# A change to a kernel

A Trainium2 kernel in raw Bass for eight cores. Each change is traced through the code before it is run; then its result is given, and at the end why.

## The inputs

From the reference program:

~~~python
kernel_name = 'mk_recurrent_d1_jaxref_1024_2796e7'
def setup_inputs(seed: int = 0):
    np.random.seed(seed)
    _w = jnp.asarray
    def _L0_attn_setup():
        import jax, jax.numpy as jnp
        import numpy as np
        PALACE_N = 64
        PALACE_BLOCK = 8
        def _palace_base():
            pid = jnp.arange(PALACE_N) // PALACE_BLOCK
            intra = pid[:, None] == pid[None, :]
            return jnp.where(intra, 1.0, 0.5).astype(jnp.float32)
        def _get_mask(T, inter_palace_weight):
            base = _palace_base()
            ii = jnp.arange(T) % PALACE_N
            base_T = base[ii[:, None], ii[None, :]]
            intra = (base_T == 1.0).astype(jnp.float32)
            inter = (base_T < 1.0).astype(jnp.float32)
            return intra + jax.nn.sigmoid(inter_palace_weight) * inter
        key = jax.random.key(seed)
        ks = jax.random.split(key, 5)
        B, T, D = (4, 2048, 1024)
        x = jax.random.normal(ks[0], (B, T, D), dtype=jnp.float32)
        s = 1.0 / np.sqrt(D)
        Wq = jax.random.normal(ks[1], (D, D), dtype=jnp.float32) * s
        Wk = jax.random.normal(ks[2], (D, D), dtype=jnp.float32) * s
        Wv = jax.random.normal(ks[3], (D, D), dtype=jnp.float32) * s
        inter_palace_weight = jnp.float32(0.1)
        return {'x': x, 'Wq': Wq, 'Wk': Wk, 'Wv': Wv, 'inter_palace_weight': inter_palace_weight}
    _L0_attn_in = _L0_attn_setup()
    def _L0_ffn_setup():
        import jax, jax.numpy as jnp
        import numpy as np
        EPS = 1e-05
        def _quantize(W):
            gamma = jnp.mean(jnp.abs(W))
            return jnp.clip(jnp.round(W / (gamma + EPS)), -1.0, 1.0)
        key = jax.random.key(seed)
        k_x, k_w1, k_b1, k_w2, k_b2 = jax.random.split(key, 5)
        n_embd = 1024
        d_ff = 4 * n_embd
        B, S = (4, 4096)
        bound1 = 1.0 / np.sqrt(n_embd)
        bound2 = 1.0 / np.sqrt(d_ff)
        x = jax.random.normal(k_x, (B, S, n_embd), dtype=jnp.float32)
        W1 = jax.random.uniform(k_w1, (d_ff, n_embd), jnp.float32, -bound1, bound1)
        b1 = jax.random.uniform(k_b1, (d_ff,), jnp.float32, -bound1, bound1)
        W2 = jax.random.uniform(k_w2, (n_embd, d_ff), jnp.float32, -bound2, bound2)
        b2 = jax.random.uniform(k_b2, (n_embd,), jnp.float32, -bound2, bound2)
        return {'x': x, 'W1': W1, 'b1': b1, 'W2': W2, 'b2': b2}
    _L0_ffn_in = _L0_ffn_setup()
    _d = {
        "L0_attn_x": _L0_attn_in["x"],
        "L0_attn_Wq": _L0_attn_in["Wq"],
        "L0_attn_Wk": _L0_attn_in["Wk"],
        "L0_attn_Wv": _L0_attn_in["Wv"],
        "L0_attn_inter_palace_weight": _L0_attn_in["inter_palace_weight"],
        "L0_ffn_W1": _L0_ffn_in["W1"],
        "L0_ffn_b1": _L0_ffn_in["b1"],
        "L0_ffn_W2": _L0_ffn_in["W2"],
        "L0_ffn_b2": _L0_ffn_in["b2"],
    }
    _x0 = _d["L0_attn_x"]
    _d["L0_attn_x"] = jax.random.normal(jax.random.fold_in(jax.random.key(seed), 1), (8, 2048, 1024), dtype=_x0.dtype)
    del _x0
    return _d
~~~

## The kernel

This version passes the check below. Parts that the changes do not touch are left out, as marked.

~~~python
import contextlib
import numpy as np
import concourse.bass as bass
import concourse.mybir as mybir
from concourse.bass_utils import run_bass_kernel_spmd
F32 = mybir.dt.float32
BF16 = mybir.dt.bfloat16
AF = mybir.ActivationFunctionType
ALU = mybir.AluOpType
AX = mybir.AxisListType
T, D, F = 2048, 1024, 4096
H, HD = 16, 64
HP = H // 2
DC = D // 128
KC = T // 128
TS = T // 512
NQ = 4
FCQ = F // NQ // 128
NITP = HP * TS
NGR = NITP * KC // 2
NGAM = F * D // (128 * 2048)
ARENA = 209152
XR = 8
PR = 11
TR = 5
NRAW = 8
QR = 3
SR = 2
GR = 3
HR = 3
EARLY = 5
NWARM = 12
KX = 13
ER = 8
RR = 20
PRE = [("K", 0, 0), ("Q", 0), ("K", 0, 1), ("K", 0, 2)]
PRE_AT = dict(zip((7, 9, 11, 14), PRE))
FFN = []
for _q in range(NQ):
    FFN += [("F1", _q, fc, ts) for fc in range(FCQ) for ts in range(TS)]
    FFN += [("F2", _q, dc, ts) for dc in range(DC) for ts in range(TS)]
F_OF = {u: i for i, u in enumerate(FFN)}
THR_SLOT = (25, 65)
FFN_FROM = 29
NVIS = NGR // 4
def build_slots():
    slot = [None] * NGR
    for i in range(1, NITP):
        slot[8 * i - (6 if i <= 6 else 10)] = ("Q", i)
    for hp in range(1, HP):
        for ts, back in enumerate((17, 15, 12, 9)):
            assert slot[32 * hp - back] is None
            slot[32 * hp - back] = ("K", hp, ts)
    for k in range(2):
        assert slot[THR_SLOT[k]] is None
        slot[THR_SLOT[k]] = ("THR", k)
    free = [g for g in range(NGR) if slot[g] is None]
    vs = [("V0", KX), ("K", 0, TS - 1)] + [("V0", tc) for tc in range(KX + 1, KC)] + [("V", tc) for tc in range(KC)]
    fs = list(FFN)
    for g in free:
        if vs:
            slot[g] = vs.pop(0)
        elif g >= FFN_FROM:
            slot[g] = fs.pop(0)
    return slot, fs
SLOT, TAIL = build_slots()
UNITS = PRE + [u for u in SLOT if u is not None] + TAIL
NPRE = len(PRE)
NATT = len(UNITS) - len(TAIL)
U_OF = {u: i for i, u in enumerate(UNITS)}
LASTF2 = [("F2", NQ - 1, dc, ts) for dc in range(DC) for ts in range(TS)]
IN_PE = {u for n, u in enumerate(LASTF2) if n % 2 == 1 or n >= len(LASTF2) - 2}
def den_turn(v):
    return v < 2 * NRAW or (v % 2 == 0 and v // 2 > NRAW)
def plan_banks():
    bank, before = {}, {}
    for i, u in enumerate(PRE):
        bank[u], before[u] = 6 + i % 2, PRE[i - 2] if i >= 2 else None
    free = [(5, None), (bank[PRE[-2]], PRE[-2]), (bank[PRE[-1]], PRE[-1])]
    for g in range(NGR + 1):
        if g < NGR and SLOT[g] is not None:
            bank[SLOT[g]], before[SLOT[g]] = free.pop(0)
        if g >= 2 and SLOT[g - 2] is not None:
            free.append((bank[SLOT[g - 2]], SLOT[g - 2]))
        if g == NGR:
            free.append((bank[SLOT[g - 1]], SLOT[g - 1]))
        if g >= 4 and g % 4 == 0 and den_turn(g // 4 - 1):
            d = ("DEN", g // 4 - 1)
            bank[d], before[d] = free.pop(0)
            free.append((bank[d], d))
    d = ("DEN", NVIS)
    bank[d], before[d] = free.pop(0)
    free.append((bank[d], d))
    last = dict(free)
    for n, u in enumerate(TAIL):
        bank[u], before[u] = n % 8, TAIL[n - 8] if n >= 8 else last.get(n)
    return bank, before
BANK, BEFORE = plan_banks()
ON_ACT = {u for u in TAIL if u[0] == "F1"} | {u for u in PRE if u[0] == "K"} | IN_PE | {("Q", i) for i in range(NRAW + 2, NITP)}
EV_AT = {}
# ... lines 101 to 103 left out
    EV_AT[_u] = _n[_u in ON_ACT]
NQZ = len(FFN) // 4
LOOP_OF = {SLOT[g]: g + 2 for g in range(NGR) if SLOT[g] is not None}
THR_EV = [LOOP_OF["THR", k] for k in range(2)]
# ... lines 108 to 126 left out
QZ_AT, NQZ_ATT = plan_quantising()
def room(g):
    left = 56 if g >= 4 and g % 4 == 0 else 21
    if g >= 2 and SLOT[g - 2] is not None:
        left -= 14 if SLOT[g - 2][0] == "Q" else 7
    if g >= 8 and g % 8 == 0:
        left -= 18
    if g >= 8 and g % 8 == 6:
        left -= 10
    for n, part in QZ_AT.get(g, []):
        left -= 13 if part else 7
    return max(left, 0)
GAM_AT = {}
# ... lines 140 to 147 left out
AHEAD = NQZ - 7
def quant_after(f):
    if f % 4 == 1 and NQZ_ATT <= f // 4 + 2 < AHEAD:
        return f // 4 + 2
    if f % 4 == 3 and 4 * (AHEAD - 8) <= f < 4 * (AHEAD - 1):
        return AHEAD + f // 4 - (AHEAD - 8)
    return None
QZ_ORDER = list(range(NQZ_ATT)) + [quant_after(F_OF[u]) for u in TAIL if quant_after(F_OF[u]) is not None]
assert sorted(QZ_ORDER) == list(range(NQZ))
QZ_POS = {n: i for i, n in enumerate(QZ_ORDER)}
STAGE = []
# ... lines 159 to 166 left out
def perm_for(t):
    pid = (np.arange(t) % 64) // 8
    return np.argsort(pid, kind="stable")
def build_nc():
    nc = bass.Bass("TRN2", target_bir_lowering=False)
    xP = nc.dram_tensor("xP", [T, D], F32, kind="ExternalInput").ap()
    xT = nc.dram_tensor("xT", [D, T], F32, kind="ExternalInput").ap()
    wqd = nc.dram_tensor("wqb", [HP * 128, DC * 128], F32, kind="ExternalInput").ap()
    wkd = nc.dram_tensor("wkb", [HP * 128, DC * 128], F32, kind="ExternalInput").ap()
    wvd = nc.dram_tensor("wvb", [2 * 128, DC * 512], F32, kind="ExternalInput").ap()
    w1d = nc.dram_tensor("w1b", [F, D], F32, kind="ExternalInput").ap()
    w2d = nc.dram_tensor("w2b", [F, D], F32, kind="ExternalInput").ap()
    b1d = nc.dram_tensor("b1r", [128, F // 128], F32, kind="ExternalInput").ap()
    b2d = nc.dram_tensor("b2r", [128, DC], F32, kind="ExternalInput").ap()
    ipwd = nc.dram_tensor("ipw", [128, 1], F32, kind="ExternalInput").ap()
    idd = nc.dram_tensor("ident", [128, 128], BF16, kind="ExternalInput").ap()
    outT = nc.dram_tensor("outT", [D, T], F32, kind="ExternalOutput").ap()
    arena = nc.alloc_sbuf_tensor("arena", [128, ARENA], mybir.dt.uint8).ap()
    def at(off, cols, dtype):
        return arena[0:128, off:off + cols * (2 if dtype == BF16 else 4)].bitcast(dtype)
    vt = at(2 * T, HP * KC * 128, BF16)
    s_of = [at(2 * T * p, T, BF16) for p in range(HP)]
    o = 2 * T + 2 * HP * KC * 128
    o_xn = o
    xn = at(o, DC * T, BF16)
# ... lines 192 to 210 left out
    xr = [at(o_xr + 2048 * i if i < 4 else o_xn + 2048 * (i - 4), 512, F32) for i in range(RR)]
# ... lines 212 to 214 left out
    ot = [at(o_att + 2048 * i, 512, F32) for i in range(ER)]
    cb = [at(o_att + 2048 * (ER + i), 512, F32) for i in range(3)]
    gb = [at(o_att + 2048 * (ER + 3) + 1024 * i, 512, BF16) for i in range(2)]
# ... lines 218 to 234 left out
    ident = at(o, 128, BF16)
# ... lines 236 to 258 left out
    ltab = at(o, 1, F32)
    o += 32
    assert o <= ARENA, o
    PS = nc.alloc_psum_tensor("PS", [128, 4096], F32).ap()
    PSh = PS.bitcast(BF16)
    def bank(i):
        return PS[:, 512 * i:512 * (i + 1)]
    def gam_buffer(i):
        return (0, 3, 4, 1, 2, 5)[i % (GR + HR)] if i < NGAM else (i - NGAM) % GR
    GAM_IN = [[i for i in range(2 * NGAM) if gam_buffer(i) == r] for r in range(GR + HR)]
    def gam_turn(i):
        return GAM_IN[gam_buffer(i)].index(i)
    def turned(tc):
        b = 4 if tc == KC - 1 else tc % 2
        return PSh[:, 1024 * b:1024 * (b + 1)]
    def ternary(n):
        return wz[n % QR] if n < AHEAD else wa[n - AHEAD]
    def v_heads(half, kc):
        return vt.rearrange("p (h k c) -> p h k c", h=HP, k=KC)[:, 4 * half:4 * half + 4, kc, :]
    def t_at(g):
        return g - 8 * NRAW + 1
    def den_end(itp):
        return 8 * min(itp + 1, NRAW) + max(itp + 1 - NRAW, 0)
    def rcp_end(itp):
        return 2 * min(itp + 1, NRAW) + max(itp + 1 - NRAW, 0)
    def sums_in(g):
        return tt[(g // 4 % 3, 4, 3, 4)[g % 4]]
    es = contextlib.ExitStack()
    def sem(name):
        return es.enter_context(nc.semaphore(name))
# ... lines 289 to 295 left out
    d_xr = [sem(f"d_xr{i}") for i in range(RR)]
    d_out = [sem(f"d_out{i}") for i in range(ER)]
    p_tr, p_v, p_h, p_u = sem("p_tr"), sem("p_v"), sem("p_h"), sem("p_u")
    p_s, p_pv, p_d = sem("p_s"), sem("p_pv"), sem("p_d")
    a_sg, a_lnv, a_rs, a_xn, a_v = sem("a_sg"), sem("a_lnv"), sem("a_rs"), sem("a_xn"), sem("a_v")
    a_exp, a_ln, a_rc, a_u = sem("a_exp"), sem("a_ln"), sem("a_rc"), sem("a_u")
    a_n, a_dh = sem("a_n"), sem("a_dh")
    v_c, v_sg, v_st, v_mv, v_xh = sem("v_c"), sem("v_sg"), sem("v_st"), sem("v_mv"), sem("v_xh")
    v_u, v_s, v_t = sem("v_u"), sem("v_s"), sem("v_t")
    v_f, v_e, v_x, v_dc, v_d, v_rc = sem("v_f"), sem("v_e"), sem("v_x"), sem("v_dc"), sem("v_d"), sem("v_rc")
    v_gam, v_gs, v_thr, v_lt, v_qz = sem("v_gam"), sem("v_gs"), sem("v_thr"), sem("v_lt"), sem("v_qz")
    v_cb, v_o, a_si = sem("v_cb"), sem("v_o"), sem("a_si")
    def wait_out_of_psum(e, units):
        on_v = [EV_AT[u] for u in units if u not in ON_ACT]
        on_a = [EV_AT[u] for u in units if u in ON_ACT]
        if on_v:
            e.wait_ge(v_u, max(on_v))
        if on_a:
            e.wait_ge(a_u, max(on_a))
    def wait_bank(e, owner):
        if owner is None:
            return
        if owner[0] != "DEN":
            wait_out_of_psum(e, [owner])
        elif owner[1] >= 2 * NRAW:
            e.wait_ge(a_ln, owner[1] // 2)
        elif owner[1] % 2 == 0:
            e.wait_ge(a_dh, owner[1] // 2 + 1)
        else:
            e.wait_ge(v_dc, 2 * (owner[1] // 2) + 1)
    def sync_program(e):
        def weights_to_sum(i):
            src = (w1d if i < NGAM else w2d)[256 * (i % NGAM):256 * (i % NGAM + 1), :]
            r, turn = gam_buffer(i), gam_turn(i)
            if turn >= 1:
                e.wait_ge(v_gam, 2 * (GAM_IN[r][turn - 1] + 1))
            e.dma_start(out=gam[r][:], in_=src.rearrange("(b p) n -> p b n", p=128)).then_inc(d_gam[r], 16)
        for tc in range(KC):
            if tc == 2:
                e.wait_ge(d_w0[0], 16)
# ... lines 336 to 340 left out
            if tc == 0:
                e.dma_start(out=ident[:], in_=idd[:]).then_inc(d_id, 16)
            if tc == XR + 1:
                e.dma_start(out=ipwt[:], in_=ipwd[:]).then_inc(d_ipw, 16)
        weights_to_sum(0)
        for i in range(1, EARLY):
            e.wait_ge(v_xh, 8 + 2 * i)
            weights_to_sum(i)
        e.wait_ge(p_tr, KC)
        weights_to_sum(EARLY)
        e.dma_start(out=b1r[:], in_=b1d[:]).then_inc(d_b1, 16)
# ... lines 352 to 364 left out
    def gpsimd_program(e):
# ... lines 366 to 374 left out
        for hp in range(1, HP):
            e.wait_ge(p_u, U_OF[("K", hp - 1, TS - 1)] + 1)
            e.dma_start(out=wk[:], in_=wkd[hp * 128:(hp + 1) * 128, :]).then_inc(d_wk, 16)
            e.wait_ge(p_u, U_OF[("Q", hp * TS - 1)] + 1)
            e.dma_start(out=wq[:], in_=wqd[hp * 128:(hp + 1) * 128, :]).then_inc(d_wq, 16)
        e.wait_ge(v_s, NITP)
        for i, u in enumerate(LASTF2):
            dc, ts = u[2], u[3]
            if i == 4:
                e.wait_ge(p_u, U_OF[("F1", NQ - 1, FCQ - 1, TS - 1)] + 1)
            if i >= RR:
                e.wait_ge(v_o, i - RR + 1)
            e.dma_start(out=xr[i % RR][:], in_=xT[dc * 128:(dc + 1) * 128, ts * 512:(ts + 1) * 512]
                        ).then_inc(d_xr[i % RR], 16)
    def tensor_program(e):
        def begin(u):
            wait_bank(e, BEFORE[u])
            if u[0] == "V0":
                e.wait_ge(a_xn, u[1] + 1)
            elif u == ("K", 0, TS - 1):
                e.wait_ge(a_xn, KC)
            elif u[0] == "K" and u[2] == 0:
                e.wait_ge(d_wk, 16 * (u[1] + 1))
            elif u[0] == "Q" and u[1] % TS == 0:
                e.wait_ge(d_wq, 16 * (u[1] // TS + 1))
            elif u[0] == "V" and u[1] == 0:
                e.wait_ge(d_wv1, 16)
            elif u[0] == "THR":
                e.wait_ge(v_gs, u[1] + 1)
            elif u[0] == "F1" and u[3] == 0:
                e.wait_ge(v_qz, QZ_POS[F_OF[u] // 4] + 1)
            elif u[0] == "F2":
                qi, dc, ts = u[1], u[2], u[3]
                if ts == 0:
                    e.wait_ge(v_qz, QZ_POS[F_OF[u] // 4] + 1)
                if dc == 0:
                    wait_out_of_psum(e, [("F1", qi, fc, ts) for fc in range(FCQ)])
                if u in IN_PE:
                    wait_out_of_psum(e, [("F2", qi - 1, dc, ts)])
        def stationary(u, c):
            if u[0] in ("V0", "V"):
                return xn[:, c * T + u[1] * 128:c * T + (u[1] + 1) * 128]
            w = {"K": wk, "Q": wq}[u[0]] if u[0] in ("K", "Q") else ternary(F_OF[u] // 4)
            return w[:, c * 128:(c + 1) * 128]
        def moving(u, c):
            if u[0] in ("V0", "V"):
                return wv[u[0] == "V"][:, c * 512:(c + 1) * 512]
            ts = u[1] % TS if u[0] == "Q" else u[-1]
            return (h if u[0] == "F2" else xn)[:, c * T + ts * 512:c * T + (ts + 1) * 512]
        def unit(u):
            begin(u)
            out = bank(BANK[u])
            last = u in IN_PE
            if last:
                dc, ts = u[2], u[3]
                e.matmul(out, ident[:], y[:, dc * T + ts * 512:dc * T + (ts + 1) * 512],
                         start=True, stop=False)
            for c in range(8):
                mm = e.matmul(out, stationary(u, c), moving(u, c),
                              start=(c == 0 and not last), stop=(c == 7))
            mm.then_inc(p_u, 1)
        def row_half(u, hh, c):
            rows = slice(64 * hh, 64 * hh + 64)
            out = bank(BANK[u])
            if u[0] == "THR":
                if c == 7 * hh:
                    mm = e.matmul(out[:, 0:1], onesf[rows, :], gsum[u[1]][rows, :],
                                  start=(hh == 0), stop=(hh == 1), tile_position=(64 * hh, 0))
                    mm.then_inc(p_u if hh == 1 else p_h, 1)
                return
            mm = e.matmul(out, stationary(u, c)[rows, :], moving(u, c)[rows, :],
                          start=(hh == 0 and c == 0), stop=(hh == 1 and c == 7), tile_position=(64 * hh, 0))
            if hh == 0 and c == 7:
                mm.then_inc(p_h, 1)
            if hh == 1 and c == 7:
                mm.then_inc(p_u, 1)
        def slot(g, part):
            upper = SLOT[g] if g < NGR else None
            lower = SLOT[g - 1] if 1 <= g <= NGR else None
            older = SLOT[g - 2] if g >= 2 else None
            for i in range(4 * part, 4 * part + 4):
                if upper is not None:
                    if i == 0:
                        begin(upper)
                    row_half(upper, 0, i)
                if i == 0 and older is not None:
                    row_half(older, 1, 7)
                if i >= 1 and lower is not None:
                    if i == 1:
                        e.wait_ge(p_h, U_OF[lower] - NPRE + 1)
                    row_half(lower, 1, i - 1)
        def transposes(tc):
            e.wait_ge(v_xh, tc + 1)
            if tc >= 2:
                e.wait_ge(a_xn, tc - 1)
            for c in range(DC):
                mm = e.transpose(turned(tc)[:, 128 * c:128 * (c + 1)],
                                 xh[tc % 4][:, c * 128:(c + 1) * 128], ident[:])
            mm.then_inc(p_tr, 1)
        def keep_clock(n):
            for i in range(n):
                e.matmul(bank(4), tt[1][:, 0:128], tt[1][:, 512:1024], start=True, stop=True)
        def v_first(tc):
            e.wait_ge(a_xn, tc + 1)
            if tc >= 2:
                e.wait_ge(a_v, tc - 1)
            for c in range(DC):
                if tc == 0 and c % 2 == 0:
                    e.wait_ge(d_w0[c // 2], 16)
                mm = e.matmul(bank(2 + tc % 2), xn[:, c * T + tc * 128:c * T + (tc + 1) * 128],
                              wv[0][:, c * 512:(c + 1) * 512], start=(c == 0), stop=(c == DC - 1))
            mm.then_inc(p_v, 1)
        def scores(gi):
            itp, kc = gi // KC, gi % KC
            hp, qs, j = itp // TS, itp % TS, kc // 2
            if gi == 0:
                e.wait_ge(a_v, KX)
            if gi == 1:
                e.wait_ge(a_xn, KC - 1)
            if kc == 0:
                wait_out_of_psum(e, [("Q", itp)])
            if kc % 4 == 0 and qs == 0:
                wait_out_of_psum(e, [("K", hp, kc // 4)])
            if gi >= 2:
                e.wait_ge(a_exp, gi - 1)
            for hh in range(2):
                rows = slice(64 * hh, 64 * hh + 64)
                if j // 2 == qs:
                    rhs = qb[itp % 2].rearrange("p (b s c) -> p b s c", b=2, s=2)[rows, :, j % 2, :]
                else:
                    rhs = qb[itp % 2][rows, 256:768]
                mm = e.matmul(bank(2 - 2 * (kc % 2) + hh), kb[hp % 2][rows, kc * 128:(kc + 1) * 128], rhs,
                              start=True, stop=True, tile_position=(64 * hh, 0))
            mm.then_inc(p_s, 1)
        e.wait_ge(v_c, 4)
        e.wait_ge(d_id, 16)
        for tc in range(KC):
# ... lines 512 to 516 left out
            if tc < 3:
                v_first(tc)
                keep_clock(4)
            if 4 <= tc <= KX:
                v_first(tc - 1)
            if tc in PRE_AT:
                unit(PRE_AT[tc])
        def pv(v, chunks):
            itp = v // 2
            hp = itp // TS
            for gi in chunks:
                kc = gi % KC
                if kc == 0 and itp >= 1:
                    e.wait_ge(a_n, itp)
                if gi == 0:
                    e.wait_ge(a_xn, KC)
                if gi == NGR:
                    wait_out_of_psum(e, [("V", tc) for tc in range(KC)])
                e.wait_ge(a_exp, gi + 1)
                if KX <= gi < KC:
                    wait_out_of_psum(e, [("V0", gi)])
                for q in range(4):
                    col = 128 * (hp * KC + kc) + 32 * q
                    mm = e.matmul(bank(4)[32 * q:32 * q + 32, :], vt[:, col:col + 32],
                                  pt[gi % PR][:, 512 * (q // 2):512 * (q // 2) + 512],
                                  start=(kc == 0), stop=(kc == KC - 1), tile_position=(0, 32 * q))
                mm.then_inc(p_pv, 1)
        def den(v):
            out = bank(BANK["DEN", v])
            wait_bank(e, BEFORE["DEN", v])
            if v < 2 * NRAW:
                for i in range(4):
                    for q in range(4):
                        mm = e.matmul(out[32 * q:32 * q + 32, :], ones32[:],
                                      pt[(8 * v + 2 * i + q // 2) % PR][:, 512 * (q % 2):512 * (q % 2) + 512],
                                      start=(i == 0), stop=(i == 3), tile_position=(0, 32 * q))
                    mm.then_inc(p_d, 1)
            else:
                e.wait_ge(v_x, v // 2 - NRAW)
                for q in range(4):
                    mm = e.matmul(out[32 * q:32 * q + 32, :], ones32[:],
                                  sums_in(4 * (v - 2))[:, 512 * (q // 2):512 * (q // 2) + 512],
                                  start=True, stop=True, tile_position=(0, 32 * q))
                mm.then_inc(p_d, 1)
        def visit(v):
            pv(v, range(8 * v, 8 * v + 4))
            if den_turn(v):
                den(v)
            pv(v, range(8 * v + 4, 8 * v + 8))
        for g in range(NGR):
            if g >= 1:
                scores(2 * g)
            if g >= 5 and g % 4 == 1:
                visit(g // 4 - 1)
            if g >= 1:
                slot(g - 1, 1)
            scores(2 * g + 1)
            slot(g, 0)
        slot(NGR - 1, 1)
        slot(NGR, 0)
        slot(NGR, 1)
        slot(NGR + 1, 0)
        visit(NVIS - 1)
        den(NVIS)
        for n, u in enumerate(TAIL):
            if n == 0:
                e.wait_ge(a_exp, NITP * KC)
            if n == 4:
                e.wait_ge(a_n, NITP)
            unit(u)
    def scalar_program(e):
        def to_xn(tc):
            e.wait_ge(p_tr, tc + 1)
            e.activation(out=xn.rearrange("p (c t) -> p c t", c=DC)[:, :, tc * 128:(tc + 1) * 128],
                         in_=turned(tc).rearrange("p (c t) -> p c t", c=DC),
                         func=AF.Copy).then_inc(a_xn, 1)
        def to_vt(tc):
            e.wait_ge(p_v, tc + 1)
            e.activation(out=v_heads(0, tc), in_=bank(2 + tc % 2).rearrange("p (h c) -> p h c", h=4),
                         func=AF.Copy).then_inc(a_v, 1)
        def exps(gi):
            b = 1024 - 1024 * (gi % 2)
            e.wait_ge(p_s, gi + 1)
            if gi >= PR:
                e.wait_ge(p_pv, gi - PR + 1)
                old = (gi - PR) // 2
                if old < 8 * NRAW:
                    e.wait_ge(p_d, old + 1)
                else:
                    e.wait_ge(v_t, t_at(old))
            e.activation(out=pt[gi % PR][:], in_=PS[:, b:b + 1024], func=AF.Exp,
                         scale=0.125, bias=-4.0).then_inc(a_exp, 1)
        e.wait_ge(v_c, 1)
        e.activation(out=ltab[:], in_=epsT[:], func=AF.Ln)
        def inverse_deviation(tc):
            e.wait_ge(v_mv, tc + 1)
            e.activation(out=lnv[tc % 2][:], in_=bmv[tc % 4][:, 1:2], func=AF.Ln,
                         bias=epsT[:, 0:1]).then_inc(a_lnv, 1)
            e.wait_ge(a_lnv, tc + 1)
            if tc >= 4:
                e.wait_ge(v_xh, tc - 3)
            e.activation(out=rsd[tc % 4][:], in_=lnv[tc % 2][:], func=AF.Exp, scale=-0.5).then_inc(a_rs, 1)
        def keys(u):
            e.wait_ge(p_u, U_OF[u] + 1)
            e.activation(out=kb[0][:, 512 * u[2]:512 * u[2] + 512], in_=bank(BANK[u]), func=AF.Copy).then_inc(a_u, 1)
        for tc in range(3):
            inverse_deviation(tc)
            to_xn(tc)
        to_vt(0)
        inverse_deviation(3)
        for tc in range(3, KC):
            if tc + 1 < KC:
                inverse_deviation(tc + 1)
            if tc >= 4:
                to_xn(tc - 1)
            if tc < KX + 2:
                to_vt(tc - 2)
            if tc == XR:
                e.wait_ge(d_ipw, 16)
                e.activation(out=sge[:], in_=ipwt[:], func=AF.Exp, scale=-1.0).then_inc(a_sg, 1)
            if tc - 1 in PRE_AT and PRE_AT[tc - 1][0] == "K":
                keys(PRE_AT[tc - 1])
        exps(0)
        to_xn(KC - 1)
        def ln_den(itp):
            if itp < NRAW:
                e.wait_ge(v_d, itp + 1)
                e.activation(out=lnd[0:64, :], in_=lnd[0:64, :], func=AF.Ln).then_inc(a_ln, 1)
            else:
                e.wait_ge(p_d, den_end(itp))
                e.wait_ge(a_rc, rcp_end(itp - 1))
                e.activation(out=lnd[:], in_=bank(BANK["DEN", 2 * itp + 2]), func=AF.Ln).then_inc(a_ln, 1)
        def recip(itp):
            e.wait_ge(a_ln, itp + 1)
            if itp >= 1:
                e.wait_ge(v_s, itp)
            if itp < NRAW:
                for hh in range(2):
                    e.activation(out=rcp[64 * hh:64 * hh + 32, :], in_=lnd[32 * hh:32 * hh + 32, :], func=AF.Exp,
                                 scale=-1.0).then_inc(a_rc, 1)
            else:
                e.activation(out=rcp[:], in_=lnd[:], func=AF.Exp, scale=-1.0).then_inc(a_rc, 1)
        def queries(itp):
            src = bank(BANK["Q", itp])
            e.wait_ge(p_u, U_OF["Q", itp] + 1)
            e.wait_ge(p_s, (itp - 1) * KC)
            e.activation(out=qb[itp % 2][:, 256:768], in_=src, func=AF.Copy, scale=sig[:, 0:1])
            e.activation(out=qb[itp % 2].rearrange("p (a c) -> p a c", a=4)[:, 0:4:3, :],
                         in_=src.rearrange("p (a c) -> p a c", a=2), func=AF.Copy).then_inc(a_u, 1)
        def numerators(itp):
            e.wait_ge(p_pv, (itp + 1) * KC)
            if itp >= 2:
                e.wait_ge(v_s, itp - 1)
            e.activation(out=un[itp % 2][:], in_=bank(4), func=AF.Copy).then_inc(a_n, 1)
        def first_half_den(itp):
            e.wait_ge(p_d, 8 * itp + 4)
            if itp >= 1:
                e.wait_ge(v_d, itp)
            e.activation(out=dh[:], in_=bank(BANK["DEN", 2 * itp]), func=AF.Copy).then_inc(a_dh, 1)
        for gi in range(2 * NGR):
            if gi >= 1:
# ... lines 678 to 691 left out
        def send(n):
            dc, ts = LASTF2[n][2], LASTF2[n][3]
            e.wait_ge(v_o, n + 1)
            e.dma_start(out=outT[dc * 128:(dc + 1) * 128, ts * 512:(ts + 1) * 512],
                        in_=ot[n % ER][:]).then_inc(d_out[n % ER], 16)
        e.wait_ge(d_b1, 16)
        for u in TAIL:
            if u[0] == "F1":
                qi, fc, ts = u[1], u[2], u[3]
                e.wait_ge(p_u, U_OF[u] + 1)
                e.activation(out=h[:, fc * T + ts * 512:fc * T + (ts + 1) * 512], in_=bank(BANK[u]),
                             func=AF.Relu, bias=b1r[:, qi * FCQ + fc:qi * FCQ + fc + 1]).then_inc(a_u, 1)
            elif u in LASTF2:
                n = LASTF2.index(u)
                if u in IN_PE:
                    e.wait_ge(p_u, U_OF[u] + 1)
                else:
                    e.wait_ge(v_u, EV_AT[u])
                if n >= 2:
                    e.wait_ge(v_cb, n - 1)
                else:
                    e.wait_ge(v_s, NITP)
                e.activation(out=gb[n % 2][:], in_=bank(BANK[u]) if u in IN_PE else sm[n // 2 % 3],
                             func=AF.Silu).then_inc(a_u if u in IN_PE else a_si, 1)
                if n >= 3:
                    send(n - 3)
        for n in range(len(LASTF2) - 3, len(LASTF2)):
            send(n)
        for i in range(ER):
            e.wait_ge(d_out[i], 16 * (len(LASTF2) // ER))
    def vector_program(e):
        e.memset(epsT[:], 1e-5).then_inc(v_c, 1)
        e.memset(ones32[:], 1.0).then_inc(v_c, 1)
        e.memset(onesf[:], 1.0).then_inc(v_c, 1)
        e.memset(tt[1][:], 0.0).then_inc(v_c, 1)
        def stats(tc):
            e.wait_ge(d_x[tc % XR], 16 * (tc // XR + 1))
            for i in range(2):
                e.bn_stats(out=bst[tc % 2][:, 6 * i:6 * i + 6],
                           in_=xs[tc % XR][:, 512 * i:512 * i + 512]).then_inc(v_st, 1)
            e.wait_ge(v_st, 2 * tc + 2)
            if tc >= 4:
                e.wait_ge(a_lnv, tc - 3)
                e.wait_ge(v_xh, tc - 3)
            e.bn_aggr(out=bmv[tc % 4][:], in_=bst[tc % 2][:]).then_inc(v_mv, 1)
        def normalise(tc):
            e.wait_ge(a_rs, tc + 1)
            e.wait_ge(v_mv, tc + 1)
            if tc >= 4:
                e.wait_ge(p_tr, tc - 3)
            e.tensor_scalar(out=xh[tc % 4][:], in0=xs[tc % XR][:], scalar1=bmv[tc % 4][:, 0:1],
                            scalar2=rsd[tc % 4][:, 0:1], op0=ALU.subtract, op1=ALU.mult).then_inc(v_xh, 1)
        def out_of_psum(u):
            i = U_OF[u]
            src = bank(BANK[u])
            e.wait_ge(p_u, i + 1)
            if u[0] == "K":
                hp, ts = u[1], u[2]
                if hp >= 2:
                    e.wait_ge(p_s, (hp - 1) * TS * KC)
                e.tensor_copy(out=kb[hp % 2][:, ts * 512:(ts + 1) * 512], in_=src).then_inc(v_u, 1)
            elif u[0] == "Q":
                itp = u[1]
                if itp == 0:
                    e.wait_ge(v_sg, 2)
                if itp >= 2:
                    e.wait_ge(p_s, (itp - 1) * KC)
                e.tensor_single_scalar(out=qb[itp % 2][:, 256:768], in_=src, scalar=sig[:, 0:1], op=ALU.mult)
                e.tensor_copy(out=qb[itp % 2].rearrange("p (a c) -> p a c", a=4)[:, 0:4:3, :],
                              in_=src.rearrange("p (a c) -> p a c", a=2)).then_inc(v_u, 1)
            elif u[0] in ("V0", "V"):
                e.tensor_copy(out=v_heads(u[0] == "V", u[1]), in_=src.rearrange("p (h c) -> p h c", h=4)).then_inc(v_u, 1)
            elif u[0] == "THR":
                k = u[1]
                e.tensor_scalar(out=thr[k][:], in0=src[:, 0:1], scalar1=0.5 / (D * F), scalar2=0.5e-5,
                                op0=ALU.mult, op1=ALU.add).then_inc(v_u, 1)
                e.wait_ge(v_u, EV_AT[u])
                e.tensor_single_scalar(out=thrn[k][:], in_=thr[k][:], scalar=-1.0, op=ALU.mult).then_inc(v_thr, 1)
            elif u[0] == "F1":
                qi, fc, ts = u[1], u[2], u[3]
                if F_OF[u] == 0:
                    e.wait_ge(d_b1, 16)
                e.tensor_scalar(out=h[:, fc * T + ts * 512:fc * T + (ts + 1) * 512], in0=src,
                                scalar1=b1r[:, qi * FCQ + fc:qi * FCQ + fc + 1], scalar2=0.0,
                                op0=ALU.add, op1=ALU.max).then_inc(v_u, 1)
            else:
                qi, dc, ts = u[1], u[2], u[3]
                yt = y[:, dc * T + ts * 512:dc * T + (ts + 1) * 512]
                if qi == 0:
                    if (dc, ts) == (0, 0):
                        e.wait_ge(d_b2, 16)
                    e.tensor_single_scalar(out=yt, in_=src, scalar=b2r[:, dc:dc + 1], op=ALU.add).then_inc(v_u, 1)
                elif qi == NQ - 1:
                    n = LASTF2.index(u)
                    e.wait_ge(v_u, EV_AT[("F2", qi - 1, dc, ts)])
                    e.wait_ge(v_s, NITP)
                    if n >= 6:
                        e.wait_ge(a_si, n // 2 - 2)
                    e.tensor_tensor(out=sm[n // 2 % 3][:], in0=yt, in1=src, op=ALU.add).then_inc(v_u, 1)
                else:
                    e.wait_ge(v_u, EV_AT[("F2", qi - 1, dc, ts)])
                    e.tensor_tensor(out=yt, in0=yt, in1=src, op=ALU.add).then_inc(v_u, 1)
        def absolute_sum(i):
            blk, k = i // 2, i // (2 * NGAM)
            r = gam_buffer(blk)
            e.wait_ge(d_gam[r], 16 * (gam_turn(blk) + 1))
            e.tensor_reduce(out=gred[:, i:i + 1], in_=gam[r][:, 1024 * (i % 2):1024 * (i % 2) + 1024],
                            axis=AX.X, op=ALU.add, apply_absolute_value=True).then_inc(v_gam, 1)
            if i % (2 * NGAM) == 2 * NGAM - 1:
                e.wait_ge(v_gam, i + 1)
                e.tensor_reduce(out=gsum[k][:], in_=gred[:, 2 * k * NGAM:2 * (k + 1) * NGAM], axis=AX.X,
                                op=ALU.add).then_inc(v_gs, 1)
        def below(n):
            k = n // 8 % 2
            e.wait_ge(v_thr, k + 1)
            pos = QZ_POS[n]
            e.wait_ge(d_stg[pos % SR], 16 * (pos // SR + 1))
            if pos >= 1:
                e.wait_ge(v_qz, pos)
            e.tensor_single_scalar(out=lt[:], in_=stg[pos % SR][:], scalar=thrn[k][:, 0:1],
                                   op=ALU.is_lt).then_inc(v_lt, 1)
        def quantised(n):
            k = n // 8 % 2
            pos = QZ_POS[n]
            e.wait_ge(v_lt, pos + 1)
            if n >= AHEAD:
                e.wait_ge(v_s, NITP)
            elif n >= QR:
                e.wait_ge(p_u, U_OF[FFN[4 * (n - QR) + 3]] + 1)
            e.scalar_tensor_tensor(out=ternary(n)[:], in0=stg[pos % SR][:], scalar=thr[k][:, 0:1], in1=lt[:],
                                   op0=ALU.is_gt, op1=ALU.subtract).then_inc(v_qz, 1)
        def tile_sum(g):
# ... lines 824 to 834 left out
            e.tensor_tensor(out=sums_in(g)[:], in0=pt[(2 * g) % PR][:], in1=pt[(2 * g + 1) % PR][:],
                            op=ALU.add).then_inc(v_t, 1)
        def four_sum(g):
            e.wait_ge(v_t, t_at(g + 1))
            e.tensor_tensor(out=sums_in(g)[:], in0=sums_in(g)[:], in1=sums_in(g + 1)[:],
                            op=ALU.add).then_inc(v_f, 1)
        def eight_sum(g):
            e.wait_ge(v_f, (g - 8 * NRAW) // 2 + 2)
            e.tensor_tensor(out=sums_in(g)[:], in0=sums_in(g)[:], in1=sums_in(g + 2)[:],
                            op=ALU.add).then_inc(v_e, 1)
        def sixteen_sum(itp):
            e.wait_ge(v_e, 2 * (itp - NRAW) + 2)
            e.tensor_tensor(out=sums_in(8 * itp)[:], in0=sums_in(8 * itp)[:], in1=sums_in(8 * itp + 4)[:],
                            op=ALU.add).then_inc(v_x, 1)
        def denominators(itp):
            e.wait_ge(p_d, den_end(itp))
            e.wait_ge(a_dh, itp + 1)
            e.tensor_tensor(out=dh[:], in0=dh[:], in1=bank(BANK["DEN", 2 * itp + 1]), op=ALU.add).then_inc(v_dc, 1)
            e.wait_ge(v_dc, 2 * itp + 1)
            if itp >= 1:
                e.wait_ge(a_rc, 2 * itp)
            e.tensor_copy(out=lnd[0:64, :], in_=dh[64:128, :]).then_inc(v_dc, 1)
            e.wait_ge(v_dc, 2 * itp + 2)
            e.tensor_tensor(out=lnd[0:64, :], in0=lnd[0:64, :], in1=dh[0:64, :], op=ALU.add).then_inc(v_d, 1)
        def attended(itp):
            hp, qs = itp // TS, itp % TS
            e.wait_ge(a_rc, rcp_end(itp))
            if itp < NRAW:
                for hh in range(2):
                    e.tensor_copy(out=rcp[64 * hh + 32:64 * hh + 64, :],
                                  in_=rcp[64 * hh:64 * hh + 32, :]).then_inc(v_rc, 1)
                e.wait_ge(v_rc, 2 * itp + 2)
            e.wait_ge(a_n, itp + 1)
            e.tensor_tensor(out=s_of[hp][:, qs * 512:(qs + 1) * 512], in0=un[itp % 2][:],
                            in1=rcp[:], op=ALU.mult).then_inc(v_s, 1)
        def product(n):
            dc, ts = LASTF2[n][2], LASTF2[n][3]
            if LASTF2[n] in IN_PE:
                e.wait_ge(a_u, EV_AT[LASTF2[n]])
            else:
                e.wait_ge(a_si, n // 2 + 1)
            if n == 0:
                e.wait_ge(v_s, NITP)
            if n >= 3:
                e.wait_ge(v_o, n - 2)
            e.tensor_tensor(out=cb[n % 3][:], in0=gb[n % 2][:], in1=s_of[dc][:, ts * 512:(ts + 1) * 512],
                            op=ALU.mult).then_inc(v_cb, 1)
        def result(n):
            e.wait_ge(d_xr[n % RR], 16 * (n // RR + 1))
            if n >= ER:
                e.wait_ge(d_out[n % ER], 16 * (n // ER))
            e.wait_ge(v_cb, n + 1)
            e.tensor_tensor(out=ot[n % ER][:], in0=cb[n % 3][:], in1=xr[n % RR][:], op=ALU.add).then_inc(v_o, 1)
        stats(0)
        for tc in range(KC):
# ... lines 890 to 894 left out
            if tc == XR + 1:
                e.wait_ge(a_sg, 1)
                e.tensor_single_scalar(out=sgp[:], in_=sge[:], scalar=1.0, op=ALU.add).then_inc(v_sg, 1)
                e.wait_ge(v_sg, 1)
                e.reciprocal(out=sig[:], in_=sgp[:]).then_inc(v_sg, 1)
            if tc - 2 in PRE_AT and PRE_AT[tc - 2][0] == "Q":
                out_of_psum(PRE_AT[tc - 2])
        for g in range(NGR + 2):
# ... lines 903 to 922 left out
            for n, part in QZ_AT.get(g, []):
                if n < NQZ_ATT:
                    (quantised if part else below)(n)
        for n, u in enumerate(TAIL):
            if n == 4:
                attended(NITP - 1)
            if u not in ON_ACT:
                out_of_psum(u)
            if u in LASTF2:
                n = LASTF2.index(u)
                if n >= 1:
                    product(n - 1)
                if n >= 2:
                    result(n - 2)
            if quant_after(F_OF[u]) is not None:
                below(quant_after(F_OF[u]))
                quantised(quant_after(F_OF[u]))
        result(len(LASTF2) - 2)
        product(len(LASTF2) - 1)
        result(len(LASTF2) - 1)
    with nc.Block() as block:
        block.tensor(tensor_program)
        block.scalar(scalar_program)
        block.vector(vector_program)
        block.sync(sync_program)
        block.gpsimd(gpsimd_program)
    es.close()
    return nc
def _blocks(wT, rows, cols):
    k, n = wT.shape[0] // rows, wT.shape[1] // cols
    return np.ascontiguousarray(wT.reshape(k, rows, n, cols).transpose(2, 1, 0, 3)).reshape(n * rows, k * cols)
def _prep_inputs(x, Wq, Wk, Wv, ipw, W1, b1, W2, b2):
    import ml_dtypes
# ... lines 956 to 965 left out
    ident = np.eye(128, dtype=ml_dtypes.bfloat16)
# ... lines 967 to 973 left out
def kernel(L0_attn_x, L0_attn_Wq, L0_attn_Wk, L0_attn_Wv, L0_attn_inter_palace_weight,
           L0_ffn_W1, L0_ffn_b1, L0_ffn_W2, L0_ffn_b2):
    in_maps, perm = _prep_inputs(L0_attn_x, L0_attn_Wq, L0_attn_Wk, L0_attn_Wv,
                                 L0_attn_inter_palace_weight, L0_ffn_W1, L0_ffn_b1,
                                 L0_ffn_W2, L0_ffn_b2)
    nc = build_nc()
    B = len(in_maps)
    res = run_bass_kernel_spmd(nc, in_maps, core_ids=list(range(B)))
    out = np.empty((B, T, D), dtype=np.float32)
    for c in range(B):
        out[c][perm] = np.asarray(res.results[c]["outT"]).T
    return out
~~~

## The check

Each version is built for the chip and then run in the instruction-level simulator with its race detector on. The run must end, and the outputs must be finite and agree with the reference within bounds. A version can fail by a data race, a semaphore race, a deadlock, NaN or inf, wrong values, a read of memory that it has not written, or a refusal by the build. The simulator fills memory that was never written with NaN and refuses most reads of bytes that still belong to an earlier tile.

## Change 1, to the kernel above

~~~diff
--- before.py
+++ after.py
@@ -30,7 +30,7 @@
 HR = 3
 EARLY = 5
 NWARM = 12
-KX = 13
+KX = 15
 ER = 8
 RR = 20
 PRE = [("K", 0, 0), ("Q", 0), ("K", 0, 1), ("K", 0, 2)]
@@ -40,8 +40,8 @@
     FFN += [("F1", _q, fc, ts) for fc in range(FCQ) for ts in range(TS)]
     FFN += [("F2", _q, dc, ts) for dc in range(DC) for ts in range(TS)]
 F_OF = {u: i for i, u in enumerate(FFN)}
-THR_SLOT = (25, 65)
-FFN_FROM = 29
+THR_SLOT = (22, 65)
+FFN_FROM = 26
 NVIS = NGR // 4
 def build_slots():
     slot = [None] * NGR
@@ -55,7 +55,7 @@
         assert slot[THR_SLOT[k]] is None
         slot[THR_SLOT[k]] = ("THR", k)
     free = [g for g in range(NGR) if slot[g] is None]
-    vs = [("V0", KX), ("K", 0, TS - 1)] + [("V0", tc) for tc in range(KX + 1, KC)] + [("V", tc) for tc in range(KC)]
+    vs = [("V", 0), ("K", 0, TS - 1), ("V0", KX)] + [("V", tc) for tc in range(1, KC)]
     fs = list(FFN)
     for g in free:
         if vs:
@@ -76,7 +76,7 @@
     bank, before = {}, {}
     for i, u in enumerate(PRE):
         bank[u], before[u] = 6 + i % 2, PRE[i - 2] if i >= 2 else None
-    free = [(5, None), (bank[PRE[-2]], PRE[-2]), (bank[PRE[-1]], PRE[-1])]
+    free = [(bank[PRE[-2]], PRE[-2]), (bank[PRE[-1]], PRE[-1]), (5, ("VF", KX - 1))]
     for g in range(NGR + 1):
         if g < NGR and SLOT[g] is not None:
             bank[SLOT[g]], before[SLOT[g]] = free.pop(0)
@@ -268,6 +268,8 @@
     GAM_IN = [[i for i in range(2 * NGAM) if gam_buffer(i) == r] for r in range(GR + HR)]
     def gam_turn(i):
         return GAM_IN[gam_buffer(i)].index(i)
+    def v_bank(tc):
+        return bank(5 if tc == KX - 1 else 2 + tc % 2)
     def turned(tc):
         b = 4 if tc == KC - 1 else tc % 2
         return PSh[:, 1024 * b:1024 * (b + 1)]
@@ -315,7 +317,9 @@
     def wait_bank(e, owner):
         if owner is None:
             return
-        if owner[0] != "DEN":
+        if owner[0] == "VF":
+            e.wait_ge(a_v, owner[1] + 1)
+        elif owner[0] != "DEN":
             wait_out_of_psum(e, [owner])
         elif owner[1] >= 2 * NRAW:
             e.wait_ge(a_ln, owner[1] // 2)
@@ -424,6 +428,17 @@
         def unit(u):
             begin(u)
             out = bank(BANK[u])
+            if u == LASTF2[-1]:
+                dc, ts = u[2], u[3]
+                for half in range(2):
+                    cols = slice(256 * half, 256 * half + 256)
+                    e.matmul(out[:, cols], ident[:], y[:, dc * T + ts * 512:dc * T + (ts + 1) * 512][:, cols],
+                             start=True, stop=False)
+                    for c in range(8):
+                        mm = e.matmul(out[:, cols], stationary(u, c), moving(u, c)[:, cols],
+                                      start=False, stop=(c == 7))
+                    mm.then_inc(p_u, 1)
+                return
             last = u in IN_PE
             if last:
                 dc, ts = u[2], u[3]
@@ -481,14 +496,14 @@
             for c in range(DC):
                 if tc == 0 and c % 2 == 0:
                     e.wait_ge(d_w0[c // 2], 16)
-                mm = e.matmul(bank(2 + tc % 2), xn[:, c * T + tc * 128:c * T + (tc + 1) * 128],
+                mm = e.matmul(v_bank(tc), xn[:, c * T + tc * 128:c * T + (tc + 1) * 128],
                               wv[0][:, c * 512:(c + 1) * 512], start=(c == 0), stop=(c == DC - 1))
             mm.then_inc(p_v, 1)
         def scores(gi):
             itp, kc = gi // KC, gi % KC
             hp, qs, j = itp // TS, itp % TS, kc // 2
             if gi == 0:
-                e.wait_ge(a_v, KX)
+                e.wait_ge(a_v, KX - 1)
             if gi == 1:
                 e.wait_ge(a_xn, KC - 1)
             if kc == 0:
@@ -533,6 +548,8 @@
                 if gi == NGR:
                     wait_out_of_psum(e, [("V", tc) for tc in range(KC)])
                 e.wait_ge(a_exp, gi + 1)
+                if gi == KX - 1:
+                    e.wait_ge(a_v, KX)
                 if KX <= gi < KC:
                     wait_out_of_psum(e, [("V0", gi)])
                 for q in range(4):
@@ -577,8 +594,9 @@
         slot(NGR, 1)
         slot(NGR + 1, 0)
         visit(NVIS - 1)
-        den(NVIS)
         for n, u in enumerate(TAIL):
+            if n == 2:
+                den(NVIS)
             if n == 0:
                 e.wait_ge(a_exp, NITP * KC)
             if n == 4:
@@ -592,7 +610,7 @@
                          func=AF.Copy).then_inc(a_xn, 1)
         def to_vt(tc):
             e.wait_ge(p_v, tc + 1)
-            e.activation(out=v_heads(0, tc), in_=bank(2 + tc % 2).rearrange("p (h c) -> p h c", h=4),
+            e.activation(out=v_heads(0, tc), in_=v_bank(tc).rearrange("p (h c) -> p h c", h=4),
                          func=AF.Copy).then_inc(a_v, 1)
         def exps(gi):
             b = 1024 - 1024 * (gi % 2)
@@ -629,7 +647,7 @@
                 inverse_deviation(tc + 1)
             if tc >= 4:
                 to_xn(tc - 1)
-            if tc < KX + 2:
+            if tc < KX + 1:
                 to_vt(tc - 2)
             if tc == XR:
                 e.wait_ge(d_ipw, 16)
@@ -638,6 +656,7 @@
                 keys(PRE_AT[tc - 1])
         exps(0)
         to_xn(KC - 1)
+        to_vt(KX - 1)
         def ln_den(itp):
             if itp < NRAW:
                 e.wait_ge(v_d, itp + 1)
@@ -703,6 +722,14 @@
                              func=AF.Relu, bias=b1r[:, qi * FCQ + fc:qi * FCQ + fc + 1]).then_inc(a_u, 1)
             elif u in LASTF2:
                 n = LASTF2.index(u)
+                if u == LASTF2[-1]:
+                    e.wait_ge(v_cb, n - 1)
+                    for half in range(2):
+                        cols = slice(256 * half, 256 * half + 256)
+                        e.wait_ge(p_u, U_OF[u] + 1 + half)
+                        e.activation(out=gb[n % 2][:, cols], in_=bank(BANK[u])[:, cols],
+                                     func=AF.Silu).then_inc(a_u, 1)
+                    continue
                 if u in IN_PE:
                     e.wait_ge(p_u, U_OF[u] + 1)
                 else:
@@ -715,10 +742,17 @@
                              func=AF.Silu).then_inc(a_u if u in IN_PE else a_si, 1)
                 if n >= 3:
                     send(n - 3)
-        for n in range(len(LASTF2) - 3, len(LASTF2)):
+        for n in range(len(LASTF2) - 4, len(LASTF2) - 1):
             send(n)
+        for half in range(2):
+            cols = slice(256 * half, 256 * half + 256)
+            n = len(LASTF2) - 1
+            dc, ts = LASTF2[n][2], LASTF2[n][3]
+            e.wait_ge(v_o, n + 1 + half)
+            e.dma_start(out=outT[dc * 128:(dc + 1) * 128, ts * 512:(ts + 1) * 512][:, cols],
+                        in_=ot[n % ER][:, cols]).then_inc(d_out[n % ER], 16)
         for i in range(ER):
-            e.wait_ge(d_out[i], 16 * (len(LASTF2) // ER))
+            e.wait_ge(d_out[i], 16 * (len(LASTF2) // ER + (i == (len(LASTF2) - 1) % ER)))
     def vector_program(e):
         e.memset(epsT[:], 1e-5).then_inc(v_c, 1)
         e.memset(ones32[:], 1.0).then_inc(v_c, 1)
@@ -938,8 +972,19 @@
                 below(quant_after(F_OF[u]))
                 quantised(quant_after(F_OF[u]))
         result(len(LASTF2) - 2)
-        product(len(LASTF2) - 1)
-        result(len(LASTF2) - 1)
+        n = len(LASTF2) - 1
+        dc, ts = LASTF2[n][2], LASTF2[n][3]
+        e.wait_ge(d_xr[n % RR], 16 * (n // RR + 1))
+        e.wait_ge(d_out[n % ER], 16 * (n // ER))
+        e.wait_ge(v_o, n - 2)
+        for half in range(2):
+            cols = slice(256 * half, 256 * half + 256)
+            e.wait_ge(a_u, EV_AT[LASTF2[n]] + half)
+            e.tensor_tensor(out=cb[n % 3][:, cols], in0=gb[n % 2][:, cols],
+                            in1=s_of[dc][:, ts * 512:(ts + 1) * 512][:, cols], op=ALU.mult).then_inc(v_cb, 1)
+            e.wait_ge(v_cb, n + 1 + half)
+            e.tensor_tensor(out=ot[n % ER][:, cols], in0=cb[n % 3][:, cols], in1=xr[n % RR][:, cols],
+                            op=ALU.add).then_inc(v_o, 1)
     with nc.Block() as block:
         block.tensor(tensor_program)
         block.scalar(scalar_program)
~~~

### Trace

1. Hunks in order.
- `KX` 13→15: the V0 split, `a_v` counts.
- `THR_SLOT`, `FFN_FROM`: slots 25→22, 29→26.
- `vs`: ("V",0), K(0,3), V0(15), then V1..V15.
- `free`: banks 6, 7, then 5 with owner ("VF",14).
- `v_bank`: chunk 14 uses bank 5. `wait_bank` gains "VF", which waits on `a_v`.
- `unit`: the last F2 unit is split into two 256-column halves of one bank, two `p_u` increments.
- `v_first`, `to_vt`: use `v_bank`. `scores(0)` waits for `a_v` 14. `pv` at gi 14 waits for 15.
- `den(NVIS)` moves behind two tail units.
- Scalar: `to_vt` limit changed, `to_vt(14)` after `to_xn(15)`. The last Silu and store are halved.
- Vector: last product and result are halved (`v_cb`, `v_o`).

2. V chunks. Is each written once? The tensor loop runs `v_first` 0, 1, 2, then `4 <= tc <= KX` gives 3..14. Scalar `tc < KX + 1` gives `to_vt` 1..13, with 0 before and 14 after. Unit V0(15) covers the last chunk. `v_first(14)` needs `a_xn` 15, from `to_xn(14)` at scalar tc=15, and `a_v` 13, from `to_vt(12)` at tc=14. No cycle appears there.

3. Does `scores(0)` overwrite undrained V data? It writes banks 2 and 3, whose last users are chunks 12 and 13. `e.wait_ge(a_v, KX - 1)` is 14, so `to_vt(13)` is done. Chunk 14 sits in bank 5. Scalar then runs `exps(0)`, `to_xn(15)`, `to_vt(14)`; their producers (`scores(0)`, `transposes(15)`, `v_first(14)`) need nothing later. `pv` reads chunks 0..13 under that earlier wait, 14 under `a_v` 15, and 15 under the V0 eviction. The reads are covered.

4. Slot table by hand. Q sits at 2, 10, 18, 26, ...; K(1,·) at 15, 17, 20, 23. Slot 22 is free for THR. `vs` has 18 entries, landing at 0, 1, 3..9, 11..14, 16, 19, 21, 24, 25. FFN starts at 27, and 256−31−28−2−18=177 FFN units are in slots. TAIL starts at FFN index 177, ("F2",2,4,1). Index 177 has remainder 1; before, the tail began at 175 and its first index with remainder 1 was also 177. Whether the visible half of `QZ_ORDER` starts unchanged depends on `NQZ_ATT`. `plan_quantising` and the GAM plan are left out, so the new THR deadline cannot be checked.

5. Bank owners. Slot 0 takes bank 6 after K(0,1), slot 1 bank 7 after K(0,2), slot 2 (Q1) bank 5 after ("VF",14). Its `begin` waits `a_v` 15, the read of bank 5 by `to_vt(14)`. Slot 3 takes bank 6 after ("V",0), complete in slot 2's first part and evicted in vector loop 2. This chain closes. ("V",0) reads chunk 0 of `xn`, already awaited, and waits `d_wv1`, whose issuing line is left out.

6. `den(64)` after units 0 and 1. Can that stall? Those units are ("F2",2,4,1) and ("F2",2,4,2), neither ts==0 nor dc==0, in banks 0 and 1, with `a_exp` 512 the only gate. DEN's bank is among 5, 6, 7. `ln_den(31)` waits for it, but units 0 and 1 need no result of it. Vector needs `attended(31)` only at n==4, and unit 4's `a_n` wait comes after `den`. Tail units in banks 5..7 wait for the owner through `last`. No cycle on printed lines.

7. Final-unit counts. LASTF2 has 32 entries; n=31 is in IN_PE and last in UNITS. `p_u` goes to `U_OF+1`, then `+2`, matching scalar's `U_OF[u] + 1 + half`. `a_u` reaches EV_AT, then EV_AT+1. `v_cb` is 31 after product(30), then 32 and 33; `v_o` is 31, then 32 and 33, and the stores wait for those. Sends 28, 29, 30 are covered by the changed range. `d_out[7]` receives five DMAs, 80, as the last wait asks; vector's earlier wait is 48. `gb[1]` reuse waits `v_cb` 30 (product 29), and `cb[1]` reuse waits `v_o` 29 (result 28). Counts agree.

8. Accumulation in the split bank. Half 1's identity matmul has `start=True`, which clears written bits of the whole 2 KiB bank. Half 0's nine matmuls precede it and none follows for those columns, so its sum survives. Half 1's later matmuls add to bits its own identity set. Values are right in isolation.

9. Who reads that bank meanwhile? Tensor issues half 0, increments `p_u`, and goes straight to half 1: `e.matmul(out[:, cols], ident[:], ...)` plus eight more, with no wait between halves. Scalar needs `e.wait_ge(p_u, U_OF[u] + 1 + half)`; for half=0 that is met when half 0 ends. It then runs `e.activation(out=gb[n % 2][:, cols], in_=bank(BANK[u])[:, cols], ...)` on columns 0:256, all 128 partitions. Tensor is writing columns 256:512 of the same bank and the same four quadrants. Does anything separate them? Scalar's other wait, `v_cb` 30, concerns product 29 and does not hold it until half 1 ends; nothing makes tensor wait for `a_u`. The Trainium skill's PSUM page says a TensorE write and a ScalarE read of one bank and quadrant collide even at disjoint columns, and that software must guard by bank. So the pair is unordered and conflicting.

10. Is it near-certain in time? Half 1 is nine 256-column matmuls, roughly 107 ns each warm, about 1 µs, starting as soon as half 0 ends. The Silu of half 0 starts in that window unless the `v_cb` wait delays it. Even then nothing orders it after half 1.

11. Weighing. The V reassignment, bank 5 handover, `den` move and semaphore totals close on printed lines. Hidden quantising and gamma plans leave a smaller deadlock risk. The main fault is the half-bank split: ScalarE reads the bank while TensorE fills its other half. The forecast is a PSUM bank conflict in the final unit.

Verdict before the run: it fails with a data race (chance of passing: 23 in 100).

### Result

The version failed with a data race.

~~~text
PsumBankConflict: PSUM bank conflict (core 0): Activation READ(PS) and the earlier PE WRITE(PS) both use PSUM bank 6, partitions 0-31, and nothing orders them: the earlier instruction is PE instruction #8470 and engine Activation is only synchronized with PE instructions through #8461.
Prior Instruction I-10474 :  PE Matmult out=[dt.float32@PS_set+3328:[[4096, 128], [1, 256]]] in=[dt.bfloat16@arena_set+94464:[[104576, 128], [1, 256]], dt.bfloat16@arena_set+61312:[[104576, 128], [1, 128]]] start_tensor_calc=False stop_tensor_calc=True tile_size=(128, 128) tile_position=(0, 0)  update:S[p_u]++1
Current Instruction I-13263 : ACT Activation out=[dt.bfloat16@arena_set+46592:[[104576, 128], [1, 256]]] in=[dt.float32@PS_set+3072:[[4096, 128], [1, 256]], 0, 1, 0] func=ActivationFunctionType.Silu  update:S[a_u]++1
~~~

## Trying a fix

Step 9 found it. Activation I-13263 reads PS column 3072, half 0 in bank 6, synchronized through PE #8461. PE #8470, I-10474, ends the nine matmuls of half 1 at column 3328, the same bank. The halves need separate banks, preserving their overlap.

~~~diff
--- before.py
+++ after.py
@@ -269,4 +269,6 @@
     def gam_turn(i):
         return GAM_IN[gam_buffer(i)].index(i)
+    def last_bank(half):
+        return bank((BANK[LASTF2[-1]] + half) % 8)
     def v_bank(tc):
         return bank(5 if tc == KX - 1 else 2 + tc % 2)
@@ -433,4 +435,7 @@
                 for half in range(2):
                     cols = slice(256 * half, 256 * half + 256)
+                    out = last_bank(half)
+                    if half == 1:
+                        wait_out_of_psum(e, [TAIL[-8]])
                     e.matmul(out[:, cols], ident[:], y[:, dc * T + ts * 512:dc * T + (ts + 1) * 512][:, cols],
                              start=True, stop=False)
@@ -728,5 +733,5 @@
                         cols = slice(256 * half, 256 * half + 256)
                         e.wait_ge(p_u, U_OF[u] + 1 + half)
-                        e.activation(out=gb[n % 2][:, cols], in_=bank(BANK[u])[:, cols],
+                        e.activation(out=gb[n % 2][:, cols], in_=last_bank(half)[:, cols],
                                      func=AF.Silu).then_inc(a_u, 1)
                     continue
~~~

Half 0 stays in bank 6 and half 1 takes bank 7. With 79 tail units, `TAIL[-8]` is unit 71, `LASTF2[24]`, bank 7's last owner; its VectorE eviction precedes the new write. Each half starts its own accumulation, and Silu follows its `p_u` count. The run reached the final Silu, so an earlier deadlock is unlikely. A fault in the final stores or in the values could still appear, but the printed counts agree. Chance of passing: 92 in 100.

The patched version passed the check.

The run confirms the patch in the simulator, race detector and value check included; the patched version was not run on a chip. It cures the fault: half 1 goes to bank 7 after `LASTF2[24]` has been evicted, while the first Silu reads bank 6. The halved last unit and its overlap stay. The one added wait is needed, because of the two banks' previous owners `begin` waits only for bank 6's. The printed code shows no other place to mend.

## Why change 1 failed

The deciding rule is in the Trainium skill's page on PSUM: engines must be ordered by bank and quadrant, not by address. Before the change one `p_u` increment followed the whole unit, so the Silu's wait covered every matmul into the bank.

A run of the failing version on a chip would go wrong if the two accesses overlap: the page measures `PSUM_COLLISION` (status 1004) and wrong read data for a TensorE write against a ScalarE read, even at disjoint columns. This kernel was not run on a chip.

The trace in hindsight. The verdict before the run was right. Step 9 decided it and holds. Step 8 rightly separated the accumulation bits, which are sound, from the conflict. Steps 4 and 5 rested partly on left-out lines (`plan_quantising`, the gamma plan, the issue of `d_wv1`), and said so; step 7's `EV_AT` count rests on left-out lines 101 to 103 too. The patched version keeps the slot table, the bank 5 handover, the `den` move and the halved counts, so its pass settles those doubts for the simulator.

To carry over. When a PSUM unit is split so that its first part can be read early, check that the engine still writing the rest does so in another bank or in other quadrants, since disjoint columns of one bank and quadrant still conflict; then check that the earlier accesses of other engines to the place where the rest goes are ordered before the new writes.
